# Layer-normalised causal attention gated by a SwiGLU feed-forward branch, plus residual

A Trainium2 kernel in raw Bass, and a series of changes to it. Each change is traced through the code, then its result is given.

The kernel normalises `x`, runs a feed-forward branch over four chunks of 512 rows and eleven weight tiles, and parks its SiLU output in DRAM. It then runs 64 attention units, one per batch and head, sums their output projections into `acc`, and writes `acc` times the parked SiLU plus `x`. Most matmul operands are held as an fp16 high and low part: ACT writes the high part, DVE the low part, and PE multiplies them in two or three passes. SP loads inputs and transposes the probabilities, while Pool builds the constants and finishes all output tiles but the last four. Each engine has its own program in one block, and only semaphores order one engine against another.

## The inputs

The reference program's inputs, by name, type and shape:

~~~text
L0_attn_x: float32 [4, 512, 512]
L0_attn_W_Q: float32 [16, 512, 128]
L0_attn_W_K: float32 [16, 512, 128]
L0_attn_W_V: float32 [16, 512, 128]
L0_attn_W_O: float32 [16, 128, 512]
L0_attn_b_Q: float32 [16, 128]
L0_attn_b_K: float32 [16, 128]
L0_attn_b_V: float32 [16, 128]
L0_attn_b_O: float32 [512]
L0_ffn_gate_w: float32 [1408, 512]
L0_ffn_up_w: float32 [1408, 512]
L0_ffn_down_w: float32 [512, 1408]
L0_ffn_gate_s: float32 [1408]
L0_ffn_up_s: float32 [1408]
L0_ffn_down_s: float32 [512]
~~~

## The kernel

This version passes the check below. Parts that the changes do not touch are left out, as marked.

~~~python
from contextlib import ExitStack
import concourse.bass as bass
from concourse import mybir
ALU = mybir.AluOpType
ACT = mybir.ActivationFunctionType
AX_X = mybir.AxisListType.X
F32 = mybir.dt.float32
F16 = mybir.dt.float16
ds = bass.ds
P = 128
B, S, D = 4, 512, 512
T = B * S
H, E = 16, 128
F = 1408
KT = D // P
TT = S // P
MT = F // P
HG = 4
NU = B * H
TAIL = T // P - TT
TAIL_ADDED = (H // HG - 1) * (T // P)
SLICES = 4 * KT
V_SL, Q_SL, K_SL, O_SL = 0, KT, 2 * KT, 3 * KT
WS = 16.0
SCORE_SCALE = float(E) ** -0.5 / WS ** 2
MASKED = -1.0e5 / SCORE_SCALE
EPS = 1e-5
SCORE_TILES = [(3, 0, 0, 0), (2, 1, 0, 512), (0, 1, 384, 896), (1, 2, 0, 1024)]
P_AT = {i: at for i, _, _, at in SCORE_TILES}
DIAGONALS = [(0, 384, 1), (1, 256, 2), (2, 128, 1)]
J_STEP = TT - 1
PB = J_STEP * (TT - 1) + TT
GAPS = [(7, 1), (10, 2)]
PW = 1280
PASSES = ((0, 0), (0, 1), (1, 0))
EXACT_STATIONARY = ((0, 0), (0, 1))
EXACT_MOVING = ((0, 0), (1, 0))
def build(nc, x, ffn_w, attn_w, cols, b_o, down_s, out):
    x_chunks = x.rearrange("(c t p) d -> c p t d", t=TT, p=P)
    x_tiles = x.rearrange("(t p) d -> t p d", p=P)
    out_tiles = out.rearrange("(t p) d -> t p d", p=P)
    parked = nc.dram_tensor("parked_silu", (T, D), F32, kind="Internal").ap()
    parked_chunks = parked.rearrange("(c t p) d -> c p t d", t=TT, p=P)
    parked_tiles = parked.rearrange("(t p) d -> t p d", p=P)
    with ExitStack() as ctx:
        def sb(name, shape, dt):
            return ctx.enter_context(nc.sbuf_tensor(name, shape, dt))
        def sem(name):
            return ctx.enter_context(nc.semaphore(name))
        group = 2 * SLICES * 512
        arena = sb("arena", [P, 69632], F16)
        def carve(at, size, dt=F16):
            part = arena[:, at:at + size * (2 if dt == F32 else 1)]
            return (part.bitcast(F32) if dt == F32 else part), at + size * (2 if dt == F32 else 1)
        fw, at = carve(group, 2 * MT * 3 * 512)
        FW = [fw.rearrange("p (s m w n) -> p s m w n", s=2, m=MT, w=3)[:, part] for part in (0, 1)]
# ... lines 57 to 64 left out
        HT = [ht.rearrange("p (a s n) -> p a s n", a=2, s=3)[:, part] for part in (0, 1)]
# ... lines 66 to 72 left out
        Z = [z.rearrange("p (s b h n) -> p s b h n", s=2, b=2, h=HG)[:, part] for part in (0, 1)]
        P_SPLIT = [p_split.rearrange("p (s b k) -> p s b k", s=2, k=P)[:, part] for part in (0, 1)]
        PT = [pt.rearrange("p (s b q) -> p s b q", s=2, q=P)[:, part] for part in (0, 1)]
        def probs_by_block(i, at):
            return probs[:, at:at + (i + 1) * P].rearrange("p (j k) -> p j k", k=P)
        def query_blocks(part, i):
            return P_SPLIT[part][:, i:i + J_STEP * i + 1:J_STEP, :]
# ... lines 80 to 88 left out
        XT = [sb(f"XT_{n}", [P, KT, T], F16) for n in ("hi", "lo")]
        V = [sb(f"V_{n}", [P, 2, TT, HG * E], F16) for n in ("hi", "lo")]
        Q = [sb(f"Q_{n}", [P, S], F16) for n in ("hi", "lo")]
        K = [sb(f"K_{n}", [P, S], F16) for n in ("hi", "lo")]
# ... lines 93 to 117 left out
        bank = [ctx.enter_context(nc.psum_tensor(f"bank{i}", [P, 512], F32)) for i in range(8)]
        GATE, UP, XB, DOWN = bank[0], bank[1], bank[2:4], bank[4:8]
        QB, KB, VB, OB = bank[2], bank[3], bank[1], bank[7]
        SC, ZB = [bank[0], bank[4], bank[5]], bank[6]
        LAST = [QB, KB, VB, OB]
        LAST_Z = [bank[4], bank[5]]
        def v_bank(t):
            return SC[0] if isinstance(t, int) and t == 1 else VB
        def xt_bank(c, k):
            return bank[2 + k] if isinstance(c, int) and c == 0 else XB[k % 2]
# ... lines 128 to 183 left out
        z_hi = sem("z_hi")
        z_lo = sem("z_lo")
        acc_ready = sem("acc_ready")
        tail_loaded = [sem("tail_loaded0"), sem("tail_loaded1")]
        last_loaded = sem("last_loaded")
        base_mul = sem("base_mul")
        base_ok = sem("base_ok")
        last_mm = sem("last_mm")
        last_mul = sem("last_mul")
        last_sum = sem("last_sum")
        last_stored = sem("last_stored")
        tail_mul = sem("tail_mul")
        tail_add = sem("tail_add")
        stored = [sem("stored0"), sem("stored1")]
        def w_at(owner, part, sl, col=0, width=512):
            at = ((owner // SLICES) % 2) * group + (part * SLICES * 512 + sl * 512 + col)
            return W[:, ds(at, width)]
        def head_of(u):
            return (u // SLICES) * HG + u % HG
        def bias_of(kind, u):
            return biases[:, ds(head_of(u) + kind * H, 1)]
        def last_z_part(part, half):
            u = NU - 1
            return Z[part][:, (u // HG) % 2, u % HG, half * 2 * P:(half + 1) * 2 * P]
        block = ctx.enter_context(nc.Block())
        @block.sync
        def _(sp):
            def load_x(c):
                for t in range(TT):
                    sp.dma_start(x_in[:, t], x_tiles[TT * c + t]).then_inc(x_loaded[t], 16)
            load_x(0)
            for m in range(2):
                sp.dma_start(ffn_in[:, m], ffn_w[m]).then_inc(ffn_loaded[m], 16)
            sp.dma_start(cols_in[:], cols).then_inc(const_loaded, 16)
            sp.dma_start(down_rows[:], down_s.partition_broadcast(P)).then_inc(const_loaded, 16)
            sp.dma_start(b_o_rows[:], b_o.partition_broadcast(P)).then_inc(const_loaded, 16)
            sp.wait_ge(xt_mm, KT)
            load_x(1)
            with sp.Fori(1, MT // 2) as i:
                for par in range(2):
                    sp.wait_ge(fw_lo, 3 * (2 * i + par - 1))
                    sp.dma_start(ffn_in[:, par], ffn_w[2 * i + par]).then_inc(ffn_loaded[par], 16)
            sp.wait_ge(fw_lo, 3 * (MT - 2))
            sp.dma_start(ffn_in[:, 0], ffn_w[MT - 1]).then_inc(ffn_loaded[0], 16)
            for c in range(2, B):
                sp.wait_ge(xt_mm, KT * c)
                load_x(c)
            sp.dma_start(w_in[:, 0], attn_w[0]).then_inc(w_loaded, 16)
            with sp.Fori(1, SLICES + 1) as sl:
                sp.wait_ge(w_lo, sl)
                sp.dma_start(w_in[:, sl % 2], attn_w[sl]).then_inc(w_loaded, 16)
            def transpose_probs(n):
                if isinstance(n, int) and n == 0:
                    sp.wait_ge(gaps_ok, 2 * len(GAPS))
                else:
                    sp.wait_ge(z_mm, n)
                for part, split in ((0, p_hi), (1, p_lo)):
                    sp.wait_ge(split, TT * (n + 1))
                    sp.sem_inc(transposing, 1)
                    sp.dma_start_transpose(out=PT[part], in_=P_SPLIT[part].rearrange("p b k -> p (b k)")
                                           ).then_inc(pt_ok[part], 16)
            transpose_probs(0)
            with sp.Fori(SLICES + 1, B * SLICES) as sl:
                sp.wait_ge(w_lo, sl)
                sp.dma_start(w_in[:, sl % 2], attn_w[sl]).then_inc(w_loaded, 16)
                transpose_probs(sl - SLICES)
            with sp.Fori((B - 1) * SLICES, NU) as n:
                transpose_probs(n)
            for t in range(TT):
                sp.wait_ge(last_sum, t + 1)
                sp.dma_start(out_tiles[TAIL + t], silu_last[:, t]).then_inc(last_stored, 16)
            sp.wait_ge(last_stored, 16 * TT)
        @block.gpsimd
        def _(pool):
            nc.gpsimd.memset(ident[:], 0.0).then_inc(blank_ok, 1)
            nc.gpsimd.memset(mask[:], 0.0).then_inc(blank_ok, 1)
            nc.gpsimd.memset(ones[:], 1.0).then_inc(ident_ok, 1)
            pool.wait_ge(blank_ok, 2)
            nc.gpsimd.affine_select(out=ident[:], in_=ident[:], compare_op=ALU.not_equal, fill=1.0, base=0,
                                    pattern=[[-1, P]], channel_multiplier=1).then_inc(ident_ok, 1)
            nc.gpsimd.affine_select(out=mask[:], in_=mask[:], compare_op=ALU.is_ge, fill=MASKED, base=0,
                                    pattern=[[0, 2], [-1, P]], channel_multiplier=1).then_inc(ident_ok, 1)
            pool.wait_ge(const_loaded, 48)
            nc.gpsimd.tensor_scalar(ffn_scales[:], cols_in[:, 3 * H:], 1.0 / WS, None, ALU.mult).then_inc(const_scaled, 1)
            nc.gpsimd.tensor_scalar(biases[:], cols_in[:, 0:3 * H], WS, None, ALU.mult).then_inc(const_scaled, 1)
            nc.gpsimd.tensor_scalar(down_rows[:], down_rows[:], 1.0 / WS, None, ALU.mult).then_inc(const_scaled, 1)
            pool.wait_ge(score_mm, 1)
            for part in (0, 1):
                for at, blocks in GAPS:
                    nc.gpsimd.memset(P_SPLIT[part][:, at:at + blocks, :], 0.0).then_inc(gaps_ok, 1)
            pool.wait_ge(park_done, 16 * B)
            with pool.Fori(0, T // P) as t:
                nc.gpsimd.tensor_copy(acc[:, t], b_o_rows[:]).then_inc(acc_ready, 1)
            def load_tail(t, par):
                pool.dma_start(x_again[:, par], x_tiles[t]).then_inc(tail_loaded[par], 16)
                pool.dma_start(silu_again[:, par], parked_tiles[t]).then_inc(tail_loaded[par], 16)
            def finish(t, par, turns):
                pool.wait_ge(tail_loaded[par], 32 * turns)
                pool.wait_ge(out_added, TAIL_ADDED + t + 1)
                nc.gpsimd.tensor_tensor(silu_again[:, par], acc[:, t], silu_again[:, par],
                                        ALU.mult).then_inc(tail_mul, 1)
                pool.wait_ge(tail_mul, t + 1)
                nc.gpsimd.tensor_tensor(silu_again[:, par], silu_again[:, par], x_again[:, par],
                                        ALU.add).then_inc(tail_add, 1)
                pool.wait_ge(tail_add, t + 1)
                pool.dma_start(out_tiles[t], silu_again[:, par]).then_inc(stored[par], 16)
            def refill(t, par, turns):
                pool.wait_ge(stored[par], 16 * turns)
                load_tail(t, par)
            pool.wait_ge(v_mm, TAIL_ADDED)
            pool.wait_ge(q_mm, TAIL_ADDED)
            for par in range(2):
                load_tail(par, par)
            with pool.Fori(0, TT // 2) as i:
                for par in range(2):
                    finish(2 * i + par, par, i + 1)
                    refill(2 * i + par + 2, par, i + 1)
            pool.dma_start(x_last, x_chunks[B - 1]).then_inc(last_loaded, 16)
            pool.dma_start(silu_last, parked_chunks[B - 1]).then_inc(last_loaded, 16)
            with pool.Fori(TT // 2, TAIL // 2 - 1) as i:
                for par in range(2):
                    finish(2 * i + par, par, i + 1)
                    refill(2 * i + par + 2, par, i + 1)
            for par in range(2):
                finish(TAIL - 2 + par, par, TAIL // 2)
            pool.wait_ge(last_loaded, 32)
            for t in range(TT):
                nc.gpsimd.tensor_tensor(acc[:, TAIL + t], acc[:, TAIL + t], silu_last[:, t], ALU.mult).then_inc(base_mul, 1)
                pool.wait_ge(base_mul, t + 1)
                nc.gpsimd.tensor_tensor(acc[:, TAIL + t], acc[:, TAIL + t], x_last[:, t], ALU.add).then_inc(base_ok, 1)
            for par in range(2):
                pool.wait_ge(stored[par], 16 * (TAIL // 2))
        @block.tensor
        def _(pe):
            def product(out, stationary, moving, tiles, first=True, last=True, passes=PASSES):
                for n, k in enumerate(tiles):
                    for i, (a, b) in enumerate(passes):
                        mm = nc.tensor.matmul(out, stationary(a, k), moving(b, k),
                                              start=first and n == 0 and i == 0,
                                              stop=last and n == len(tiles) - 1 and i == len(passes) - 1)
                return mm
            def transpose_x(c, k):
                to = xt_bank(c, k)
                if k >= 2 and to is XB[k % 2]:
                    pe.wait_ge(xt_lo, KT * c + k - 1)
                for t in range(TT):
                    if k == 0:
                        pe.wait_ge(xn_ok, TT * c + t + 1)
                    tr = nc.tensor.transpose(to[:, t * P:(t + 1) * P], x_in[:, t, k * P:(k + 1) * P], ident[:])
                tr.then_inc(xt_mm, 1)
            def project_ffn(bank_, w, c, m, exact, tiles=range(KT), first=True, last=True):
                return product(bank_[:], lambda a, k: FW[a][:, m, w, k * P:(k + 1) * P],
                               lambda b, k: XT[b][:, k, ds(c * S, S)], tiles, first, last,
                               EXACT_STATIONARY if exact else PASSES)
            def down(c, m, slot, tiles, start, stop, exact):
                for t in tiles:
                    if start and not (isinstance(c, int) and c == 0):
                        pe.wait_ge(down_scaled, TT * (c - 1) + t + 1)
                    mm = product(DOWN[t][:], lambda a, _: HT[a][:, slot, t * P:(t + 1) * P],
                                 lambda b, _: FW[b][:, m, 2, :], [0], start, stop,
                                 EXACT_MOVING if exact else PASSES)
                    if stop:
                        mm.then_inc(down_mm, 1)
            def step(c, m, slot, before, exact, split_weights=False):
                n = MT * c + m
                first, final = (isinstance(before[1], int) and before[1] == v for v in (0, MT - 1))
                if split_weights:
                    pe.wait_ge(fw_lo, 3 * m + 3)
                if isinstance(m, int) and m == 0:
                    pe.wait_ge(xt_lo, KT * (c + 1))
                pe.wait_ge(gate_silu, n)
                project_ffn(GATE, 0, c, m, exact).then_inc(gate_mm, 1)
                pe.wait_ge(ht_lo, n)
                down(*before, (0, 1), first, final, exact)
                pe.wait_ge(hidden_ok, n)
                project_ffn(UP, 1, c, m, exact).then_inc(up_mm, 1)
                down(*before, (2, 3), first, final, exact)
            def steps(c, lo, hi, exact, split_weights=False):
                with pe.Fori(lo // 2, hi // 2) as i:
                    for par in range(2):
                        step(c, 2 * i + par, par, (c, 2 * i + par - 1, 1 - par), exact, split_weights)
            def end_chunk(c, exact):
                for k in range(2, KT):
                    transpose_x(c + 1, k)
                step(c, MT - 1, 2, (c, MT - 2, 1), exact)
                step(c + 1, 0, 0, (c, MT - 1, 2), exact)
            def later_chunks(exact):
                step(0, 9, 1, (0, 8, 0), exact)
                end_chunk(0, exact)
                with pe.Fori(1, B - 1) as c:
                    step(c, 1, 1, (c, 0, 0), exact)
                    steps(c, 2, 6, exact)
                    for k in range(2):
                        transpose_x(c + 1, k)
                    steps(c, 6, 10, exact)
                    end_chunk(c, exact)
                step(B - 1, 1, 1, (B - 1, 0, 0), exact)
                steps(B - 1, 2, 10, exact)
                step(B - 1, MT - 1, 2, (B - 1, MT - 2, 1), exact)
            def attention_begins(exact):
                project_head(QB, Q_SL, 0, q_mm)
                project_head(KB, K_SL, 0, k_mm)
                pe.wait_ge(ht_lo, MT * B)
                project_v(0)
                down(B - 1, MT - 1, 2, (0, 1), False, True, exact)
                project_v(1)
                down(B - 1, MT - 1, 2, (2, 3), False, True, exact)
# ... lines 391 to 394 left out
            for k in range(KT):
                pe.wait_ge(xt_lo, k + 1)
                mm = project_ffn(GATE, 0, 0, 0, False, [k], k == 0, k == KT - 1)
            mm.then_inc(gate_mm, 1)
            pe.wait_ge(fw_lo, 2)
            project_ffn(UP, 1, 0, 0, False).then_inc(up_mm, 1)
            step(0, 1, 1, (0, 0, 0), False, True)
            steps(0, 2, 6, False, True)
            for k in range(2):
                transpose_x(1, k)
            steps(0, 6, 8, False, True)
            pe.wait_ge(lo_summed, MT)
            pe.wait_ge(xt_lo, KT + 1)
            nc.tensor.matmul(XB[0][0:1, 0:MT], ones[:], lo_sums[:], start=True, stop=True).then_inc(lo_mm, 1)
            step(0, 8, 0, (0, 7, 1), False, True)
            def project_head(bank_, sl, n, signal):
                xo = ((n // HG) % B) * S
                product(bank_[:], lambda a, k: w_at(n, a, sl + k, (n % HG) * E, E),
                        lambda b, k: XT[b][:, k, ds(xo, S)], range(KT)).then_inc(signal, 1)
            def project_v(t):
                product(v_bank(t)[:], lambda a, k: XT[a][:, k, ds((t % (T // P)) * P, P)],
                        lambda b, k: w_at(t, b, V_SL + k), range(KT)).then_inc(v_mm, 1)
            def scores():
                for i, b_, col, _ in SCORE_TILES:
                    width = (i + 1) * P
                    mm = product(SC[b_][:, col:col + width], lambda a, _: Q[a][:, i * P:(i + 1) * P],
                                 lambda b, _: K[b][:, 0:width], [0])
                    if i != 2:
                        mm.then_inc(score_mm, 1)
            def weigh_v(u):
                def part(a, b, j, first=False, last=False):
                    return nc.tensor.matmul(ZB[:, j * P:], V[a][:, (u // HG) % 2, j, ds((u % HG) * E, E)],
                                            PT[b][:, (J_STEP + 1) * j:J_STEP * j + TT, :].rearrange("p i q -> p (i q)"),
                                            start=first, stop=last)
# ... lines 429 to 436 left out
            def weigh_last_v():
# ... lines 438 to 440 left out
                for half in (0, 1):
# ... lines 442 to 448 left out
                    mm.then_inc(z_mm, 1)
            def project_out(to, t, heads=range(HG), first=True, last=True):
                return product(to, lambda a, j: Z[a][:, (t // TT) % 2, j, ds((t % TT) * P, P)],
                               lambda b, j: w_at(t, b, O_SL + j), heads, first, last)
            def unit(u, v=True, out=True, more_w=True):
                if more_w:
                    pe.wait_ge(w_lo, u + 13)
                pe.wait_ge(q_lo, u + 1)
                project_head(QB, Q_SL, u + 1, q_mm)
                pe.wait_ge(k_lo, u + 1)
                project_head(KB, K_SL, u + 1, k_mm)
                if v:
                    pe.wait_ge(v_lo, u + 4)
                    project_v(u + 4)
                if out and not v:
                    project_out_tile(u - 4)
                elif not (isinstance(u, int) and u == 0):
                    pe.wait_ge(z_lo, u)
                pe.wait_ge(exp_ok, u + 1)
                pe.wait_ge(q_lo, u + 2)
                pe.wait_ge(k_lo, u + 2)
                scores()
                if out and v:
                    project_out_tile(u - 4)
                if out and not v:
                    pe.wait_ge(z_lo, u)
                weigh_v(u)
            def project_out_tile(t):
                if isinstance(t, int) and t == 0:
                    pe.wait_ge(down_scaled, TT * B)
                else:
                    pe.wait_ge(out_added, t)
                project_out(OB[:], t).then_inc(out_mm, 1)
# ... lines 482 to 500 left out
            with pe.Fori(1, 4) as u:
                unit(u, out=False)
            unit(4)
            with pe.Fori(5, 48) as u:
                unit(u)
            pe.wait_ge(w_lo, B * SLICES)
            with pe.Fori(48, 60) as u:
                unit(u, more_w=False)
            pe.wait_ge(v_lo, NU)
            pe.wait_ge(z_lo, 60)
            with pe.Fori(60, 63) as u:
                unit(u, v=False, more_w=False)
            project_out_tile(59)
            for heads in (range(2), [2]):
                if heads == [2]:
                    pe.wait_ge(z_lo, NU - 1)
                for t in range(TT):
                    if t == TT - 1 and heads != [2]:
                        pe.wait_ge(out_added, 60)
# ... lines 520 to 522 left out
            for half in (0, 1):
                pe.wait_ge(z_lo, NU + half)
                for t in (2 * half, 2 * half + 1):
                    project_out(LAST[t][:], 60 + t, [HG - 1], first=False).then_inc(last_mm, 1)
        @block.scalar
        def _(act):
            def split_ffn(m, par):
                act.wait_ge(ffn_loaded[par], 16 * (m // 2 + 1))
                for w in range(3):
                    nc.scalar.activation(FW[0][:, m, w, :], ffn_in[:, par, w], ACT.Copy, scale=WS).then_inc(fw_hi, 1)
                if not (isinstance(m, int) and m == 0):
                    sum_lo(m - 1)
            def sum_lo(m):
                act.wait_ge(fw_lo, 3 * m + 3)
                if not (isinstance(m, int) and m == 0):
                    act.wait_ge(lo_summed, m)
                nc.scalar.activation(lo_abs[:], FW[1][:, m].rearrange("p w n -> p (w n)"), ACT.Abs,
                                     accum_out=lo_sums[:, ds(m, 1)]).then_inc(lo_summed, 1)
            def split_attn(sl):
                act.wait_ge(w_loaded, 16 * (sl + 1))
                nc.scalar.activation(w_at(sl, 0, sl % SLICES), w_in[:, sl % 2], ACT.Copy, scale=WS).then_inc(w_hi, 1)
            def root(c):
                act.wait_ge(var_ok, c + 1)
                nc.scalar.activation(std[:], var_eps[:], ACT.Sqrt).then_inc(std_ok, 1)
            def split_x(c, k):
                act.wait_ge(xt_mm, KT * c + k + 1)
                nc.scalar.activation(XT[0][:, k, ds(c * S, S)], xt_bank(c, k)[:], ACT.Copy).then_inc(xt_hi, 1)
            def silu_down(c, tiles):
                for t in tiles:
                    act.wait_ge(down_scaled, TT * c + t + 1)
                    nc.scalar.activation(ffn_out[:, t], ffn_out[:, t], ACT.Silu).then_inc(down_silu, 1)
            def park(c):
                act.wait_ge(down_silu, TT * (c + 1))
                act.dma_start(parked_chunks[c], ffn_out).then_inc(park_done, 16)
            def step(c, m, slot, down_of=None):
                n = MT * c + m
                act.wait_ge(gate_mm, n + 1)
                nc.scalar.activation(silu_gate, GATE[:], ACT.Silu, scale=ffn_scales[:, ds(m, 1)]).then_inc(gate_silu, 1)
                if down_of is not None:
                    silu_down(down_of, (0, 1))
                act.wait_ge(hidden_ok, n + 1)
                nc.scalar.activation(HT[0][:, slot], hidden, ACT.Copy).then_inc(ht_hi, 1)
                if down_of is not None:
                    silu_down(down_of, (2, 3))
                    park(down_of)
            def steps(c, lo, hi, ahead=0):
                with act.Fori(lo // 2, hi // 2) as i:
                    for par in range(2):
                        step(c, 2 * i + par, par)
                        if ahead:
                            split_ffn(2 * i + par + ahead, (par + ahead) % 2)
                        if c >= 2:
                            split_attn(2 * i + par - 2 + 8 * (c - 2))
            def end_chunk(c):
                split_x(c + 1, 2)
                split_x(c + 1, 3)
                step(c, MT - 1, 2)
                step(c + 1, 0, 0, down_of=c)
            root(0)
            split_ffn(0, 0)
            for k in range(KT):
                split_x(0, k)
            act.wait_ge(const_scaled, 3)
            split_ffn(1, 1)
            step(0, 0, 0)
            split_ffn(2, 0)
            step(0, 1, 1)
            split_ffn(3, 1)
            root(1)
            steps(0, 2, 4, ahead=2)
            split_ffn(6, 0)
            steps(0, 4, 6, ahead=3)
            split_x(1, 0)
            split_x(1, 1)
            steps(0, 6, 8, ahead=3)
            sum_lo(MT - 1)
            step(0, 8, 0)
            step(0, 9, 1)
            end_chunk(0)
            for c in range(1, B):
                step(c, 1, 1)
                if c < B - 1:
                    root(c + 1)
                    steps(c, 2, 6)
                    split_x(c + 1, 0)
                    split_x(c + 1, 1)
                    steps(c, 6, 10)
# ... lines 610 to 612 left out
            def split_heads(n):
                act.wait_ge(q_mm, n + 1)
                nc.scalar.activation(Q[0][:], QB[:], ACT.Identity, bias=bias_of(0, n)).then_inc(q_hi, 1)
                act.wait_ge(k_mm, n + 1)
                nc.scalar.activation(K[0][:], KB[:], ACT.Identity, bias=bias_of(1, n)).then_inc(k_hi, 1)
            def split_v(t):
                act.wait_ge(v_mm, t + 1)
                nc.scalar.activation(V[0][:, (t // TT) % 2, t % TT, :], v_bank(t)[:], ACT.Copy).then_inc(v_hi, 1)
            def exps(n):
                act.wait_ge(negated, n + 1)
                for i, b_, col, at in SCORE_TILES:
                    width = (i + 1) * P
                    e = nc.scalar.activation(probs[:, at:at + width], SC[b_][:, col:col + width], ACT.Exp,
                                             bias=neg_max[:, i:i + 1], scale=SCORE_SCALE,
                                             accum_out=row_sum[:, i:i + 1])
                e.then_inc(exp_ok, 1)
            def split_probs(n):
                if not (isinstance(n, int) and n == 0):
                    act.wait_ge(pt_ok[0], 16 * n)
                act.wait_ge(inverted, n + 1)
                for i, _, _, at in SCORE_TILES:
                    nc.scalar.activation(query_blocks(0, i), probs_by_block(i, at), ACT.Copy,
                                         scale=inv_sum[:, i:i + 1]).then_inc(p_hi, 1)
            def split_z(u):
                act.wait_ge(z_mm, u + 1)
                nc.scalar.activation(Z[0][:, (u // HG) % 2, u % HG, :], ZB[:], ACT.Identity,
                                     bias=bias_of(2, u)).then_inc(z_hi, 1)
            def unit(u, v=True, more_w=True):
                split_heads(u + 1)
                if v:
                    split_v(u + 4)
                if more_w:
                    split_attn(u + SLICES)
                if not v:
                    split_z(u)
                exps(u + 1)
                split_probs(u + 1)
                if v:
                    split_z(u)
# ... lines 652 to 672 left out
        def _(dve):
            def split_ffn(m, par, parts=range(3)):
                for w in parts:
                    dve.wait_ge(fw_hi, 3 * m + w + 1)
                    nc.vector.scalar_tensor_tensor(out=FW[1][:, m, w, :], in0=ffn_in[:, par, w], scalar=WS,
                                                   in1=FW[0][:, m, w, :], op0=ALU.mult,
                                                   op1=ALU.subtract).then_inc(fw_lo, 1)
            def split_attn(sl):
                dve.wait_ge(w_hi, sl + 1)
                nc.vector.scalar_tensor_tensor(out=w_at(sl, 1, sl % SLICES), in0=w_in[:, sl % 2], scalar=WS,
                                               in1=w_at(sl, 0, sl % SLICES), op0=ALU.mult,
                                               op1=ALU.subtract).then_inc(w_lo, 1)
            def normalise(c):
                for t in range(TT):
                    dve.wait_ge(x_loaded[t], 16 * (c + 1))
                    nc.vector.bn_stats(out=stats[:, t], in_=x_in[:, t]).then_inc(stats_ok, 1)
                for t in range(TT):
                    dve.wait_ge(stats_ok, TT * c + t + 1)
                    nc.vector.bn_aggr(out=moments[:, t], in_=stats[:, t]).then_inc(moments_ok, 1)
                dve.wait_ge(moments_ok, TT * (c + 1))
                nc.vector.tensor_scalar(var_eps[:], moments[:, :, 1], EPS, None, ALU.add).then_inc(var_ok, 1)
                dve.wait_ge(std_ok, c + 1)
                nc.vector.reciprocal(rstd0[:], std[:]).then_inc(rstd_step, 1)
                dve.wait_ge(rstd_step, 4 * c + 1)
                nc.vector.tensor_tensor(newton_a[:], rstd0[:], rstd0[:], ALU.mult).then_inc(rstd_step, 1)
                dve.wait_ge(rstd_step, 4 * c + 2)
                nc.vector.scalar_tensor_tensor(out=newton_b[:], in0=newton_a[:], scalar=-0.5, in1=var_eps[:],
                                               op0=ALU.mult, op1=ALU.mult).then_inc(rstd_step, 1)
                dve.wait_ge(rstd_step, 4 * c + 3)
                nc.vector.scalar_tensor_tensor(out=rstd[:], in0=newton_b[:], scalar=1.5, in1=rstd0[:],
                                               op0=ALU.add, op1=ALU.mult).then_inc(rstd_step, 1)
                dve.wait_ge(rstd_step, 4 * c + 4)
                for t in range(TT):
                    nc.vector.tensor_scalar(x_in[:, t], x_in[:, t], moments[:, t, 0:1], rstd[:, t:t + 1],
                                            ALU.subtract, ALU.mult).then_inc(xn_ok, 1)
            def split_x(c, k):
                dve.wait_ge(xt_hi, KT * c + k + 1)
                nc.vector.tensor_tensor(XT[1][:, k, ds(c * S, S)], xt_bank(c, k)[:], XT[0][:, k, ds(c * S, S)],
                                        ALU.subtract).then_inc(xt_lo, 1)
            def scale_down(c, tiles):
                for t in tiles:
                    dve.wait_ge(down_mm, TT * c + t + 1)
                    if t == 0 and not (isinstance(c, int) and c == 0):
                        dve.wait_ge(park_done, 16 * c)
                    nc.vector.tensor_tensor(ffn_out[:, t], DOWN[t][:], down_rows[:], ALU.mult).then_inc(down_scaled, 1)
            def step(c, m, slot, down_of=None):
                n = MT * c + m
                if down_of is not None:
                    scale_down(down_of, (0, 1))
                dve.wait_ge(gate_silu, n + 1)
                dve.wait_ge(up_mm, n + 1)
                nc.vector.scalar_tensor_tensor(out=hidden, in0=UP[:], scalar=ffn_scales[:, ds(MT + m, 1)],
                                               in1=silu_gate, op0=ALU.mult, op1=ALU.mult).then_inc(hidden_ok, 1)
                dve.wait_ge(ht_hi, n + 1)
                nc.vector.tensor_tensor(HT[1][:, slot], hidden, HT[0][:, slot], ALU.subtract).then_inc(ht_lo, 1)
                if down_of is not None:
                    scale_down(down_of, (2, 3))
            def steps(c, lo, hi, ahead=0):
                with dve.Fori(lo // 2, hi // 2) as i:
                    for par in range(2):
                        step(c, 2 * i + par, par)
                        if ahead:
                            split_ffn(2 * i + par + ahead, (par + ahead) % 2)
                        if c >= 2:
                            split_attn(2 * i + par - 2 + 8 * (c - 2))
            def end_chunk(c):
                split_x(c + 1, 2)
                split_x(c + 1, 3)
                step(c, MT - 1, 2)
                step(c + 1, 0, 0, down_of=c)
            normalise(0)
            split_ffn(0, 0, [0])
            for k in range(KT):
                split_x(0, k)
            split_ffn(0, 0, [1, 2])
            dve.wait_ge(const_scaled, 3)
            split_ffn(1, 1)
            step(0, 0, 0)
            split_ffn(2, 0)
            step(0, 1, 1)
            split_ffn(3, 1)
            normalise(1)
            steps(0, 2, 4, ahead=2)
            split_ffn(6, 0)
            steps(0, 4, 6, ahead=3)
            split_x(1, 0)
            split_x(1, 1)
            steps(0, 6, 8, ahead=3)
            dve.wait_ge(lo_mm, 1)
            nc.vector.tensor_reduce(lo_total[:], XB[0][0:1, 0:MT], AX_X, ALU.add).then_inc(lo_known, 1)
            dve.wait_ge(lo_known, 1)
            nc.vector.tensor_scalar(exact_flag[:], lo_total[:], 0.0, None, ALU.is_equal).then_inc(lo_known, 1)
            step(0, 8, 0)
            step(0, 9, 1)
            end_chunk(0)
            for c in range(1, B):
                step(c, 1, 1)
                if c < B - 1:
                    normalise(c + 1)
                    steps(c, 2, 6)
                    split_x(c + 1, 0)
                    split_x(c + 1, 1)
                    steps(c, 6, 10)
# ... lines 776 to 778 left out
            def split_heads(n):
                dve.wait_ge(q_hi, n + 1)
                nc.vector.scalar_tensor_tensor(out=Q[1][:], in0=QB[:], scalar=bias_of(0, n), in1=Q[0][:],
                                               op0=ALU.add, op1=ALU.subtract).then_inc(q_lo, 1)
                dve.wait_ge(k_hi, n + 1)
                nc.vector.scalar_tensor_tensor(out=K[1][:], in0=KB[:], scalar=bias_of(1, n), in1=K[0][:],
                                               op0=ALU.add, op1=ALU.subtract).then_inc(k_lo, 1)
            def split_v(t):
                dve.wait_ge(v_hi, t + 1)
                at = (t // TT) % 2
                nc.vector.tensor_tensor(V[1][:, at, t % TT, :], v_bank(t)[:], V[0][:, at, t % TT, :],
                                        ALU.subtract).then_inc(v_lo, 1)
            def maxima(n):
                for b_, col, blocks in DIAGONALS:
                    dve.wait_ge(score_mm, 3 * n + b_ + 1)
                    nc.vector.tensor_tensor(SC[b_][:, col:col + blocks * P], SC[b_][:, col:col + blocks * P],
                                            mask[:, 0:blocks, :].rearrange("p b k -> p (b k)"),
                                            ALU.add).then_inc(masked, 1)
                dve.wait_ge(masked, 3 * n + 3)
                for i, b_, col, _ in SCORE_TILES:
                    r = nc.vector.reduce_max(row_max[:, i:i + 1], SC[b_][:, col:col + (i + 1) * P], AX_X)
                r.then_inc(maxed, 1)
                dve.wait_ge(maxed, n + 1)
                nc.vector.tensor_scalar(neg_max[:], row_max[:], -SCORE_SCALE, None, ALU.mult).then_inc(negated, 1)
            def invert_sums(n):
                dve.wait_ge(exp_ok, n + 1)
                nc.vector.reciprocal(inv_sum[:], row_sum[:]).then_inc(inverted, 1)
            def split_probs(n):
                if not (isinstance(n, int) and n == 0):
                    dve.wait_ge(pt_ok[1], 16 * n)
                for g, (i, _, _, at) in enumerate(SCORE_TILES):
                    dve.wait_ge(p_hi, TT * n + g + 1)
                    nc.vector.scalar_tensor_tensor(out=query_blocks(1, i), in0=probs_by_block(i, at),
                                                   scalar=inv_sum[:, i:i + 1], in1=query_blocks(0, i),
                                                   op0=ALU.mult, op1=ALU.subtract).then_inc(p_lo, 1)
            def split_z(u):
                dve.wait_ge(z_hi, u + 1)
                at = (u // HG) % 2
                nc.vector.scalar_tensor_tensor(out=Z[1][:, at, u % HG, :], in0=ZB[:], scalar=bias_of(2, u),
                                               in1=Z[0][:, at, u % HG, :], op0=ALU.add,
                                               op1=ALU.subtract).then_inc(z_lo, 1)
            def add_out(t):
                dve.wait_ge(out_mm, t + 1)
                o = t % (T // P)
                nc.vector.scalar_tensor_tensor(out=acc[:, o], in0=OB[:], scalar=WS ** -2, in1=acc[:, o],
                                               op0=ALU.mult, op1=ALU.add).then_inc(out_added, 1)
            def unit(u, v=True, out=True, more_w=True):
                split_heads(u + 1)
                if v:
                    split_v(u + 4)
                if more_w:
                    split_attn(u + SLICES)
                if out and not v:
                    add_out(u - 4)
                maxima(u + 1)
                if not v:
                    split_z(u)
                invert_sums(u + 1)
                if out and v:
                    add_out(u - 4)
                split_probs(u + 1)
                if v:
                    split_z(u)
# ... lines 842 to 862 left out
            for half in (0, 1):
                dve.wait_ge(z_hi, NU + half)
                nc.vector.scalar_tensor_tensor(out=last_z_part(1, half), in0=LAST_Z[half][:, 0:2 * P],
                                               scalar=bias_of(2, NU - 1), in1=last_z_part(0, half),
                                               op0=ALU.add, op1=ALU.subtract).then_inc(z_lo, 1)
            for t in range(TT):
                if t == 0:
                    dve.wait_ge(base_ok, TT)
                dve.wait_ge(last_mm, t + 1)
                nc.vector.scalar_tensor_tensor(out=silu_last[:, t], in0=LAST[t][:], scalar=WS ** -2,
                                               in1=silu_last[:, t], op0=ALU.mult, op1=ALU.mult).then_inc(last_mul, 1)
                dve.wait_ge(last_mul, t + 1)
                nc.vector.tensor_tensor(silu_last[:, t], silu_last[:, t], acc[:, TAIL + t],
                                        ALU.add).then_inc(last_sum, 1)
def kernel(L0_attn_x, L0_attn_W_Q, L0_attn_W_K, L0_attn_W_V, L0_attn_W_O, L0_attn_b_Q, L0_attn_b_K, L0_attn_b_V,
           L0_attn_b_O, L0_ffn_gate_w, L0_ffn_up_w, L0_ffn_down_w, L0_ffn_gate_s, L0_ffn_up_s, L0_ffn_down_s):
    import numpy as np
    import concourse.bacc as bacc
    from concourse.bass_utils import run_bass_kernel_spmd
    x = np.ascontiguousarray(L0_attn_x).reshape(T, D)
    def up_like(w):
        return np.asarray(w).reshape(MT, P, KT, P).transpose(0, 3, 2, 1).reshape(MT, P, 1, 512)
    down = np.asarray(L0_ffn_down_w).T.reshape(MT, P, 1, D)
    ffn_w = np.ascontiguousarray(np.concatenate([up_like(L0_ffn_gate_w), up_like(L0_ffn_up_w), down], axis=2))
    def by_feature(w):
        return np.asarray(w).reshape(H // HG, HG, KT, P, E).transpose(0, 2, 3, 1, 4).reshape(H // HG, KT, P, HG * E)
# ... lines 889 to 897 left out
    args = [nc.dram_tensor(f"{n}_dram", a.shape, F32, kind="ExternalInput").ap() for n, a in arrays.items()]
    out = nc.dram_tensor("out_dram", (T, D), F32, kind="ExternalOutput").ap()
# ... lines 900 to 903 left out
~~~

## The check

Each version is built for the chip and then run in the instruction-level simulator with its race detector on. The run must end, and the outputs must be finite and agree with the reference within bounds. A version can fail by a data race (a PSUM bank conflict among them), a semaphore race, a deadlock, NaN or inf, wrong values, a read of memory that it has not written, or a refusal by the build. The simulator fills memory that was never written with NaN and refuses most reads of bytes that still belong to an earlier tile.

## Change 1, to the kernel above

~~~diff
--- before.py
+++ after.py
@@ -32,6 +32,7 @@
 PB = J_STEP * (TT - 1) + TT
 GAPS = [(7, 1), (10, 2)]
 PW = 1280
+AHEAD = [(2, (4, 5)), (3, (6,)), (4, (7, 8)), (5, (9, 10))]
 PASSES = ((0, 0), (0, 1), (1, 0))
 EXACT_STATIONARY = ((0, 0), (0, 1))
 EXACT_MOVING = ((0, 0), (1, 0))
@@ -190,6 +191,7 @@
         base_ok = sem("base_ok")
         last_mm = sem("last_mm")
         last_mul = sem("last_mul")
+        pool_sum = sem("pool_sum")
         last_sum = sem("last_sum")
         last_stored = sem("last_stored")
         tail_mul = sem("tail_mul")
@@ -250,7 +252,7 @@
             with sp.Fori((B - 1) * SLICES, NU) as n:
                 transpose_probs(n)
             for t in range(TT):
-                sp.wait_ge(last_sum, t + 1)
+                sp.wait_ge(pool_sum if t < 2 else last_sum, t % 2 + 1)
                 sp.dma_start(out_tiles[TAIL + t], silu_last[:, t]).then_inc(last_stored, 16)
             sp.wait_ge(last_stored, 16 * TT)
         @block.gpsimd
@@ -300,17 +302,24 @@
                     refill(2 * i + par + 2, par, i + 1)
             pool.dma_start(x_last, x_chunks[B - 1]).then_inc(last_loaded, 16)
             pool.dma_start(silu_last, parked_chunks[B - 1]).then_inc(last_loaded, 16)
-            with pool.Fori(TT // 2, TAIL // 2 - 1) as i:
+            with pool.Fori(TT // 2, TT) as i:
                 for par in range(2):
                     finish(2 * i + par, par, i + 1)
                     refill(2 * i + par + 2, par, i + 1)
-            for par in range(2):
-                finish(TAIL - 2 + par, par, TAIL // 2)
             pool.wait_ge(last_loaded, 32)
             for t in range(TT):
                 nc.gpsimd.tensor_tensor(acc[:, TAIL + t], acc[:, TAIL + t], silu_last[:, t], ALU.mult).then_inc(base_mul, 1)
                 pool.wait_ge(base_mul, t + 1)
                 nc.gpsimd.tensor_tensor(acc[:, TAIL + t], acc[:, TAIL + t], x_last[:, t], ALU.add).then_inc(base_ok, 1)
+            for par in range(2):
+                finish(2 * TT + par, par, TT + 1)
+                refill(2 * TT + par + 2, par, TT + 1)
+            for par in range(2):
+                finish(TAIL - 2 + par, par, TAIL // 2)
+            for t in (0, 1):
+                pool.wait_ge(last_mul, t + 1)
+                nc.gpsimd.tensor_tensor(silu_last[:, t], silu_last[:, t], acc[:, TAIL + t],
+                                        ALU.add).then_inc(pool_sum, 1)
             for par in range(2):
                 pool.wait_ge(stored[par], 16 * (TAIL // 2))
         @block.tensor
@@ -461,6 +470,7 @@
                     pe.wait_ge(v_lo, u + 4)
                     project_v(u + 4)
                 if out and not v:
+                    pe.wait_ge(z_lo, 60)
                     project_out_tile(u - 4)
                 elif not (isinstance(u, int) and u == 0):
                     pe.wait_ge(z_lo, u)
@@ -507,7 +517,6 @@
             with pe.Fori(48, 60) as u:
                 unit(u, more_w=False)
             pe.wait_ge(v_lo, NU)
-            pe.wait_ge(z_lo, 60)
             with pe.Fori(60, 63) as u:
                 unit(u, v=False, more_w=False)
             project_out_tile(59)
@@ -565,12 +574,10 @@
                 if down_of is not None:
                     silu_down(down_of, (2, 3))
                     park(down_of)
-            def steps(c, lo, hi, ahead=0):
+            def steps(c, lo, hi):
                 with act.Fori(lo // 2, hi // 2) as i:
                     for par in range(2):
                         step(c, 2 * i + par, par)
-                        if ahead:
-                            split_ffn(2 * i + par + ahead, (par + ahead) % 2)
                         if c >= 2:
                             split_attn(2 * i + par - 2 + 8 * (c - 2))
             def end_chunk(c):
@@ -589,15 +596,14 @@
             step(0, 1, 1)
             split_ffn(3, 1)
             root(1)
-            steps(0, 2, 4, ahead=2)
-            split_ffn(6, 0)
-            steps(0, 4, 6, ahead=3)
+            for m, ahead in AHEAD:
+                step(0, m, m % 2)
+                for tile in ahead:
+                    split_ffn(tile, tile % 2)
+            sum_lo(MT - 1)
             split_x(1, 0)
             split_x(1, 1)
-            steps(0, 6, 8, ahead=3)
-            sum_lo(MT - 1)
-            step(0, 8, 0)
-            step(0, 9, 1)
+            steps(0, 6, 10)
             end_chunk(0)
             for c in range(1, B):
                 step(c, 1, 1)
@@ -727,12 +733,10 @@
                 nc.vector.tensor_tensor(HT[1][:, slot], hidden, HT[0][:, slot], ALU.subtract).then_inc(ht_lo, 1)
                 if down_of is not None:
                     scale_down(down_of, (2, 3))
-            def steps(c, lo, hi, ahead=0):
+            def steps(c, lo, hi):
                 with dve.Fori(lo // 2, hi // 2) as i:
                     for par in range(2):
                         step(c, 2 * i + par, par)
-                        if ahead:
-                            split_ffn(2 * i + par + ahead, (par + ahead) % 2)
                         if c >= 2:
                             split_attn(2 * i + par - 2 + 8 * (c - 2))
             def end_chunk(c):
@@ -752,18 +756,19 @@
             step(0, 1, 1)
             split_ffn(3, 1)
             normalise(1)
-            steps(0, 2, 4, ahead=2)
-            split_ffn(6, 0)
-            steps(0, 4, 6, ahead=3)
+            for m, ahead in AHEAD:
+                step(0, m, m % 2)
+                for tile in ahead:
+                    split_ffn(tile, tile % 2)
             split_x(1, 0)
             split_x(1, 1)
-            steps(0, 6, 8, ahead=3)
+            step(0, 6, 0)
             dve.wait_ge(lo_mm, 1)
             nc.vector.tensor_reduce(lo_total[:], XB[0][0:1, 0:MT], AX_X, ALU.add).then_inc(lo_known, 1)
             dve.wait_ge(lo_known, 1)
             nc.vector.tensor_scalar(exact_flag[:], lo_total[:], 0.0, None, ALU.is_equal).then_inc(lo_known, 1)
-            step(0, 8, 0)
-            step(0, 9, 1)
+            step(0, 7, 1)
+            steps(0, 8, 10)
             end_chunk(0)
             for c in range(1, B):
                 step(c, 1, 1)
@@ -871,6 +876,7 @@
                 dve.wait_ge(last_mm, t + 1)
                 nc.vector.scalar_tensor_tensor(out=silu_last[:, t], in0=LAST[t][:], scalar=WS ** -2,
                                                in1=silu_last[:, t], op0=ALU.mult, op1=ALU.mult).then_inc(last_mul, 1)
+            for t in (2, 3):
                 dve.wait_ge(last_mul, t + 1)
                 nc.vector.tensor_tensor(silu_last[:, t], silu_last[:, t], acc[:, TAIL + t],
                                         ALU.add).then_inc(last_sum, 1)
~~~

The change splits the FFN weight tiles earlier following `AHEAD`, moves the `lo_mm` reduction between DVE steps 6 and 7, reorders Pool's tail with two final sums under `pool_sum`, and moves PE's `z_lo` wait into `unit`. Two things are to be checked: whether PE can reach the `lo_mm` matmul without DVE's step 7, and whether Pool's final sums read finished `silu_last` and `acc` tiles.

PE's step 7 waits for `gate_silu`, `ht_lo` and `hidden_ok` at 7, which ACT and DVE steps 0 to 6 supply, and for `fw_lo` at 24. `AHEAD` splits tiles 4 to 10 before step 6 on both engines, so `fw_lo` reaches 33, and `sum_lo(MT - 1)` brings `lo_summed` to 11. DVE's `split_x(1, 0)` brings `xt_lo` to 5. The DVE part of this all stands ahead of DVE's wait for `lo_mm`, and the ACT part needs nothing behind that wait, so PE reaches the matmul while DVE waits. PE's step 8 waits for `ht_lo` at 8, behind the reduction, so bank 2 is still intact when it is read.

Pool's base loop runs after tile 7, whose `finish` waits for `out_added` at 56, past sum 47 on `acc` tile 15. DVE waits for `base_ok` at 4 before it writes `silu_last` and increments `last_mul`. Pool's sums wait for `last_mul` at 1 and 2, so both operands are complete. SP asks `pool_sum` and `last_sum` for 1 and 2, and each receives two increments. PE's wait for `z_lo` at 60 still stands ahead of `project_out_tile(56)`, the first read of unit 59's part of `Z`.

Verdict: it passes the check.

Result: the version passed the check.

## Change 2, on top of change 1

~~~diff
--- before.py
+++ after.py
@@ -353,7 +353,7 @@
                                  EXACT_MOVING if exact else PASSES)
                     if stop:
                         mm.then_inc(down_mm, 1)
-            def step(c, m, slot, before, exact, split_weights=False):
+            def step(c, m, slot, before, exact, split_weights=False, in_between=None):
                 n = MT * c + m
                 first, final = (isinstance(before[1], int) and before[1] == v for v in (0, MT - 1))
                 if split_weights:
@@ -366,6 +366,8 @@
                 down(*before, (0, 1), first, final, exact)
                 pe.wait_ge(hidden_ok, n)
                 project_ffn(UP, 1, c, m, exact).then_inc(up_mm, 1)
+                if in_between:
+                    in_between()
                 down(*before, (2, 3), first, final, exact)
             def steps(c, lo, hi, exact, split_weights=False):
                 with pe.Fori(lo // 2, hi // 2) as i:
@@ -377,7 +379,8 @@
                 step(c, MT - 1, 2, (c, MT - 2, 1), exact)
                 step(c + 1, 0, 0, (c, MT - 1, 2), exact)
             def later_chunks(exact):
-                step(0, 9, 1, (0, 8, 0), exact)
+                step(0, 7, 1, (0, 6, 0), exact)
+                steps(0, 8, 10, exact)
                 end_chunk(0, exact)
                 with pe.Fori(1, B - 1) as c:
                     step(c, 1, 1, (c, 0, 0), exact)
@@ -411,11 +414,11 @@
             steps(0, 2, 6, False, True)
             for k in range(2):
                 transpose_x(1, k)
-            steps(0, 6, 8, False, True)
-            pe.wait_ge(lo_summed, MT)
-            pe.wait_ge(xt_lo, KT + 1)
-            nc.tensor.matmul(XB[0][0:1, 0:MT], ones[:], lo_sums[:], start=True, stop=True).then_inc(lo_mm, 1)
-            step(0, 8, 0, (0, 7, 1), False, True)
+            def sum_all_lo():
+                pe.wait_ge(lo_summed, MT)
+                pe.wait_ge(xt_lo, KT + 1)
+                nc.tensor.matmul(XB[0][0:1, 0:MT], ones[:], lo_sums[:], start=True, stop=True).then_inc(lo_mm, 1)
+            step(0, 6, 0, (0, 5, 1), False, True, in_between=sum_all_lo)
             def project_head(bank_, sl, n, signal):
                 xo = ((n // HG) % B) * S
                 product(bank_[:], lambda a, k: w_at(n, a, sl + k, (n % HG) * E, E),
~~~

The change issues the `lo_sums` matmul inside PE's step 6, between the `UP` projection and the second `down` call, and moves steps 7 and 8 into `later_chunks`. Two things are to be checked: whether `lo_summed` and `xt_lo` reach their awaited values without PE work issued after that point, and whether steps 7 to 9 read only finished `FW` tiles without their own `fw_lo` waits.

`sum_all_lo` waits for `lo_summed` at 11 and `xt_lo` at 5. On ACT, `split_ffn` of tiles 1 to 10 gives ten increments of `lo_summed` and `sum_lo(MT - 1)` the eleventh, all ahead of `steps(0, 6, 10)`. The last steps before them, step 5 on ACT and DVE, need `gate_mm` and `up_mm` at 6 from PE's step 5. `split_x(1, 0)` needs `xt_mm` at 5 from `transpose_x(1, 0)`, which PE issues before step 6. Nothing later on PE is needed. The matmul writes bank 2 and `DOWN` is banks 4 to 7; the Trainium skill's PSUM page says a starting matmul clears written-bits only in its own bank, so the open `down` sums survive.

DVE adds 3 to `fw_lo` per tile, each after the matching `fw_hi`. `sum_lo(MT - 1)` waits for `fw_lo` at 33, which is eleven tiles. PE passes `lo_summed` at 11 inside step 6, so both parts of every `FW` tile are complete before steps 7 to 9 read them.

Verdict: it passes the check.

Result: the version passed the check.

## Change 3, on top of change 2

~~~diff
--- before.py
+++ after.py
@@ -520,6 +520,7 @@
             with pe.Fori(48, 60) as u:
                 unit(u, more_w=False)
             pe.wait_ge(v_lo, NU)
+            pe.wait_ge(z_lo, 60)
             with pe.Fori(60, 63) as u:
                 unit(u, v=False, more_w=False)
             project_out_tile(59)
@@ -577,7 +578,7 @@
                 if down_of is not None:
                     silu_down(down_of, (2, 3))
                     park(down_of)
-            def steps(c, lo, hi):
+            def steps(c, lo, hi, ahead=0):
                 with act.Fori(lo // 2, hi // 2) as i:
                     for par in range(2):
                         step(c, 2 * i + par, par)
~~~

The change adds a PE wait for `z_lo` at 60 ahead of the loop over units 60 to 62 and gives ACT's `steps` an `ahead` parameter that its body does not read. Two things are to be checked: whether `z_lo` can reach 60 using only PE work issued before that wait, and whether every ACT call of `steps` emits the instructions the other engines' semaphore counts expect.

`z_lo` gains one increment per `split_z` up to unit 62, so 60 means DVE's `split_z(59)`, which follows ACT's through `z_hi`. In `unit(59)` those engines ask PE for head 60 (`q_mm` and `k_mm` at 61), value tile 63, the scores of unit 60, output tile 55 and `z_mm` at 60. PE's own unit 59 projects head `u + 1`, calls `project_v(63)`, `scores()` and `project_out_tile(55)`, and ends with `weigh_v(59)`. That loop stands before the new wait. Unit 60, behind the wait, projects head 61, which none of these needs, so the wait is met.

ACT's loop body in `steps` is unchanged: `step` twice a trip, and `split_attn` after each when `c >= 2`. `steps(0, 6, 10)` gives steps 6 to 9 one `gate_silu` and one `ht_hi` each. Tiles 0 to 3 are split by direct calls and 4 to 10 by `AHEAD`, so `fw_hi` reaches 33, the value DVE asks for at `m` 10, `w` 2.

Verdict: it passes the check.

Result: the version passed the check.

## Change 4, on top of change 1

~~~diff
--- before.py
+++ after.py
@@ -353,7 +353,7 @@
                                  EXACT_MOVING if exact else PASSES)
                     if stop:
                         mm.then_inc(down_mm, 1)
-            def step(c, m, slot, before, exact, split_weights=False):
+            def step(c, m, slot, before, exact, split_weights=False, in_between=None):
                 n = MT * c + m
                 first, final = (isinstance(before[1], int) and before[1] == v for v in (0, MT - 1))
                 if split_weights:
@@ -366,6 +366,8 @@
                 down(*before, (0, 1), first, final, exact)
                 pe.wait_ge(hidden_ok, n)
                 project_ffn(UP, 1, c, m, exact).then_inc(up_mm, 1)
+                if in_between:
+                    in_between()
                 down(*before, (2, 3), first, final, exact)
             def steps(c, lo, hi, exact, split_weights=False):
                 with pe.Fori(lo // 2, hi // 2) as i:
@@ -470,7 +472,6 @@
                     pe.wait_ge(v_lo, u + 4)
                     project_v(u + 4)
                 if out and not v:
-                    pe.wait_ge(z_lo, 60)
                     project_out_tile(u - 4)
                 elif not (isinstance(u, int) and u == 0):
                     pe.wait_ge(z_lo, u)
~~~

The change gives PE's `step` an optional `in_between` callback, called after the `UP` projection, and removes the wait for `z_lo` at 60 from `unit`. Two things are to be checked: whether every call of `step` keeps the order of `UP` and `down` matmuls that other engines rely on, and whether `project_out_tile(u - 4)` in units 60 to 62 reads `Z` only after its last head is written.

Every printed call of PE's `step` passes five or six positional arguments, so `in_between`, the seventh, stays `None`. `UP` still increments `up_mm` before the second `down`, and the first place holds.

In unit 60, `project_out_tile(56)` reads `Z` half (56 // 4) % 2 = 0, heads 0 to 3. Head 3 there is unit 59, since 59 // 4 is 14 and 59 % 4 is 3. By then PE has waited for `z_lo` at 59 in unit 59, `v_lo` at 64, `q_lo` and `k_lo` at 61, and `out_added` at 56. In DVE's `unit(59)` the splits of head 60 and value tile 63 and `add_out(55)` all come before `split_z(59)`. On ACT, `split_z(59)` follows `exps(60)` and the four copies of `split_probs(60)`. The wait `pe.wait_ge(z_lo, u)` for 60 stands after `scores()`, behind the read. So the matmul for head 3 can read `Z[0]` before ACT's `split_z(59)` has written it, and nothing orders the two.

Verdict: it fails with a data race.

Result: the version failed with a data race.

~~~text
RaceCondition: Single-core race (core 0)
READ(arena) without proper synchronization with prior op WRITE(arena) which is Activation instruction #970, but this READ is only synchronized with Activation instructions through #965.
Prior Instruction I-5981 : ACT Activation out=[dt.float16@arena_set:R[Activation_tmp_5979][[69632, 128], [1, 512]]] in=[dt.float32@bank6_set:[[512, 128], [1, 512]], dt.float32@biases_set:R[Activation_tmp_5963][[48, 128], [1, 1]], 1, 0] func=ActivationFunctionType.Identity  update:S[z_hi]++1
Current Instruction I-5092 :  PE Matmult out=[dt.float32@bank7_set:[[512, 128], [1, 512]]] in=[dt.float16@arena_set+24064:[[69632, 128], [1, 512]], dt.float16@arena_set:R[PE_tmp_5090][[69632, 128], [1, 128]]] start_tensor_calc=False stop_tensor_calc=False tile_size=(128, 128) tile_position=(0, 0) 
~~~
